# A change to a kernel

A Trainium2 kernel in Tile. Each change is traced through the code before it is run; then its result is given, and at the end why.

## The inputs

From the reference program:

~~~python
kernel_name = 'mk_rec_standalone_d1_rec_eca47e'
def setup_inputs(seed: int = 0):
    np.random.seed(seed)
    _w = jnp.asarray
    def _rec_inputs():
        import jax
        import jax.numpy as jnp
        _rk = jax.random.key(seed)
        r_x = -0.000520686 + 1.00062 * jax.random.normal(jax.random.fold_in(_rk, 1), (4096, 32, 16), jnp.float32)
        return r_x
    r_x = _rec_inputs()
    def _L0_rec_setup():
        import jax, jax.numpy as jnp
        import numpy as np
        EPS = 1e-05
        ROWS, FIELDS, EMB = (4096, 32, 16)
        def _batchnorm(h, gamma, beta):
            mean = jnp.mean(h, axis=(0, 2), keepdims=True)
            var = jnp.var(h, axis=(0, 2), keepdims=True)
            return (h - mean) * jax.lax.rsqrt(var + EPS) * gamma[None, :, None] + beta[None, :, None]
        def _cin_layer(out, x, W, b, gamma, beta):
            r, _, e = x.shape
            h = jnp.einsum('rne,rfe->rnfe', out, x).reshape(r, -1, e)
            h = jnp.einsum('rce,oc->roe', h, W) + b[None, :, None]
            return _batchnorm(h, gamma, beta)
        key = jax.random.key(seed)
        k = jax.random.split(key, 5)
        x = jax.random.normal(k[0], (ROWS, FIELDS, EMB), dtype=jnp.float32)
        W1 = jax.random.normal(k[1], (128, 1024), dtype=jnp.float32) * (1.0 / np.sqrt(1024))
        b1 = jax.random.normal(k[2], (128,), dtype=jnp.float32) * 0.01
        W2 = jax.random.normal(k[3], (128, 2048), dtype=jnp.float32) * (1.0 / np.sqrt(2048))
        b2 = jax.random.normal(k[4], (128,), dtype=jnp.float32) * 0.01
        g1 = jnp.ones((128,), jnp.float32)
        beta1 = jnp.zeros((128,), jnp.float32)
        g2 = jnp.ones((128,), jnp.float32)
        beta2 = jnp.zeros((128,), jnp.float32)
        return {'x': x, 'W1': W1, 'b1': b1, 'g1': g1, 'beta1': beta1, 'W2': W2, 'b2': b2, 'g2': g2, 'beta2': beta2}
    _L0_rec_all = _L0_rec_setup()
    _L0_rec_in = {k: v for k, v in _L0_rec_all.items() if k in ('W1', 'b1', 'g1', 'beta1', 'W2', 'b2', 'g2', 'beta2', )}
    del _L0_rec_all
    return {
        "r_x": r_x,
        "L0_rec_W1": _L0_rec_in["W1"],
        "L0_rec_b1": _L0_rec_in["b1"],
        "L0_rec_g1": _L0_rec_in["g1"],
        "L0_rec_beta1": _L0_rec_in["beta1"],
        "L0_rec_W2": _L0_rec_in["W2"],
        "L0_rec_b2": _L0_rec_in["b2"],
        "L0_rec_g2": _L0_rec_in["g2"],
        "L0_rec_beta2": _L0_rec_in["beta2"],
    }
~~~

## The kernel

This version passes the check below.

~~~python
from contextlib import ExitStack
import concourse.bass as bass
import concourse.tile as tile
from concourse import mybir
from concourse._compat import with_exitstack
FP = mybir.dt.float32
AF = mybir.ActivationFunctionType
ALU = mybir.AluOpType
AX = mybir.AxisListType
P = 128
ROWS, FIELDS, EMB = 4096, 32, 16
SITES = ROWS * EMB
T = 1024
NT = SITES // T
BLK = 512
NB = SITES // BLK
KEEP = 64
EPS = 1e-5
OFF_A, OFF_B, OFF_D = (1, 1), (0, 5), (18, -3)
XROWS = 50
SB = 8
def fields(off):
    return [
        (off[0] + (2 * gh + gl) * off[1] + i) % FIELDS
        for gh in range(2) for i in range(FIELDS) for gl in range(2)
    ]
def pairs():
    a, b, d = (fields(o) for o in (OFF_A, OFF_B, OFF_D))
    c = b[64:] + b[:64]
    return [list(zip(*xy)) for xy in ((a, b), (a, d), (c, d), (b, d))]
SQUARES = next(m for m, c in enumerate(pairs()) if any(n == f for n, f in c))
def segments(widths, t):
    c = 0
    for w in widths.get(t, [T]):
        yield c, w
        c += w
@with_exitstack
def tile_cin(ctx: ExitStack, tc: tile.TileContext, x, w1, w2, wl, bn, sel, out):
    nc = tc.nc
    const = ctx.enter_context(tc.tile_pool(name="const", bufs=1))
    dram = ctx.enter_context(tc.tile_pool(name="dram", bufs=1, space=bass.MemoryType.DRAM))
    psum = ctx.enter_context(tc.tile_pool(name="psum", bufs=3, space=bass.MemoryType.PSUM))
    psmall = ctx.enter_context(tc.tile_pool(name="psmall", bufs=1, space=bass.MemoryType.PSUM))
    w1_sb = const.tile([P, 4, P], FP, tag="w1", name="w1_sb")
    w1m_sb = const.tile([P, 4, P], FP, tag="w1m", name="w1m_sb")
    nc.scalar.dma_start(w1_sb, w1[0])
    nc.scalar.dma_start(w1m_sb, w1[1])
    bn_sb = const.tile([P, 6], FP, tag="bn", name="bn_sb")
    nc.scalar.dma_start(bn_sb, bn)
    b1, g1, beta1, b2, g2, beta2 = (bn_sb[:, k : k + 1] for k in range(6))
    wl_sb = const.tile([P, SB, P], FP, tag="wl", name="wl_sb")
    wlm_sb = const.tile([P, P], FP, tag="wlm", name="wlm_sb")
    wlh_sb = const.tile([P, P], FP, tag="wlh", name="wlh_sb")
    selm = const.tile([P, SB + 1], FP, tag="selm", name="selm")
    nc.scalar.dma_start(wlh_sb, bass.AP(wl.tensor, wl.offset, [[P, 16], [0, SB], [1, P]]))
    nc.scalar.dma_start(wlm_sb, bass.AP(wl.tensor, wl.offset + 16 * P, [[P, 16], [0, SB], [1, P]]))
    nc.scalar.dma_start(selm, sel[:, 4 * P :])
    w2_sb = const.tile([P, 16, P], FP, tag="w2", name="w2_sb")
    sel_sb = const.tile([KEEP, 4, P], FP, tag="sel", name="sel_sb")
    for m in range(4):
        if m == SQUARES:
            nc.vector.scalar_tensor_tensor(
                w1_sb[:, m, :], w1m_sb[:, m, :], selm[:, SB : SB + 1], w1_sb[:, m, :], ALU.mult, ALU.add
            )
        else:
            nc.vector.tensor_tensor(w1_sb[:, m, :], w1_sb[:, m, :], w1m_sb[:, m, :], ALU.add)
    nc.vector.tensor_tensor(wlh_sb, wlh_sb, wlm_sb, ALU.add)
    for g in range(SB):
        nc.vector.tensor_scalar(wl_sb[:, g, :], wlh_sb, selm[:, g : g + 1], None, ALU.mult)
    d1 = const.tile([P, ROWS], FP, tag="d1", name="d1")
    stats1 = const.tile([P, NB + 4, 6], FP, tag="stats1", name="stats1")
    def sums(ps, w, d, lo, row, stats, n):
        for k in range(0, w, BLK):
            e = min(k + BLK, w)
            nc.vector.bn_stats(stats[:, n, :], ps[:, k:e])
            n += 1
        nc.vector.tensor_reduce(
            d[lo:, row : row + w // EMB],
            ps[lo:, :w].rearrange("p (r e) -> p r e", e=EMB),
            AX.X,
            ALU.add,
        )
        return n
    def batchnorm(stats, n, bias, gamma, beta, l):
        mv = const.tile([P, 2], FP, tag=f"mv{l}", name=f"mv{l}")
        nc.vector.bn_aggr(mv, stats[:, :n, :].rearrange("p a b -> p (a b)"))
        ve = const.tile([P, 1], FP, tag=f"ve{l}", name=f"ve{l}")
        nc.vector.tensor_scalar(ve, mv[:, 1:2], EPS, None, ALU.add)
        sd = const.tile([P, 1], FP, tag=f"sd{l}", name=f"sd{l}")
        nc.scalar.activation(sd, ve, AF.Sqrt)
        mean = const.tile([P, 1], FP, tag=f"mean{l}", name=f"mean{l}")
        nc.vector.tensor_tensor(mean, mv[:, 0:1], bias, ALU.add)
        r = const.tile([P, 1], FP, tag=f"r{l}", name=f"r{l}")
        nc.vector.reciprocal(r, sd)
        c = const.tile([P, 1], FP, tag=f"c{l}", name=f"c{l}")
        nc.vector.tensor_scalar(c, r, r, ve, ALU.mult, ALU.mult)
        nc.vector.tensor_scalar(c, c, -0.5, 1.5, ALU.mult, ALU.add)
        ss = const.tile([P, 3], FP, tag=f"ss{l}", name=f"ss{l}")
        nc.vector.tensor_scalar(ss[:, 0:1], r, c, gamma, ALU.mult, ALU.mult)
        ms = const.tile([P, 1], FP, tag=f"ms{l}", name=f"ms{l}")
        nc.vector.tensor_tensor(ms, mean, ss[:, 0:1], ALU.mult)
        nc.vector.tensor_tensor(ss[:, 1:2], beta, ms, ALU.subtract)
        bs = const.tile([P, 1], FP, tag=f"bs{l}", name=f"bs{l}")
        nc.vector.scalar_tensor_tensor(bs, bias, ss[:, 0:1], ss[:, 1:2], ALU.mult, ALU.add)
        nc.vector.tensor_scalar(ss[:, 2:3], bs, float(EMB), None, ALU.mult)
        return ss
    WIDTHS1 = {0: [256, 256, 512], NT - 1: [512, 256, 256]}
    h = [dram.tile([KEEP, T], FP, tag=f"h{t}", name=f"h{t}") for t in range(NT)]
    n1 = 0
    with ExitStack() as l1:
        apool = l1.enter_context(tc.tile_pool(name="apool", bufs=3))
        xpool = l1.enter_context(tc.tile_pool(name="xpool", bufs=3))
        lpool = l1.enter_context(tc.tile_pool(name="lpool", bufs=2))
        zlpool = l1.enter_context(tc.tile_pool(name="zlpool", bufs=2))
        zpool = l1.enter_context(tc.tile_pool(name="zpool", bufs=4))
        kpool = l1.enter_context(tc.tile_pool(name="kpool", bufs=3))
        zls = {}
        def leftover(t, c0, w):
            l = lpool.tile([P, 2, T], FP, tag="l", name="l")
            for k in range(2):
                nc.sync.dma_start(
                    l[:, k, :w],
                    bass.AP(
                        x.tensor, x.offset + (t * XROWS + 16 * k) * T + c0, [[T, 16], [XROWS * T, SB], [1, w]]
                    ),
                )
            z = zls[t][1]
            nc.vector.tensor_tensor(z[:, c0 : c0 + w], l[:, 0, :w], l[:, 1, :w], ALU.mult)
        for t in range(NT):
            if t % SB == 0:
                zls = {t: (t, zlpool.tile([P, T], FP, tag="zl", name="zl"))}
            zl = zls[t - t % SB][1]
            for c0, w in segments(WIDTHS1, t):
                a = apool.tile([P, T], FP, tag="a", name="a")
                cbd = xpool.tile([P, 3, T], FP, tag="x", name="cbd")
                for dst, off in ((a[:, :w], OFF_A), (cbd[:, 1, :w], OFF_B), (cbd[:, 2, :w], OFF_D)):
                    for gh in range(2):
                        nc.sync.dma_start(
                            dst[KEEP * gh : KEEP * (gh + 1)],
                            bass.AP(
                                x.tensor,
                                x.offset + (t * XROWS + off[0] + 2 * gh * off[1]) * T + c0,
                                [[T, FIELDS], [off[1] * T, 2], [1, w]],
                            ),
                        )
                if t == 0:
                    leftover(t, c0, w)
                elif t % SB == 0:
                    leftover(t, 0, T)
                nc.scalar.copy(cbd[:KEEP, 0, :w], cbd[KEEP:, 1, :w])
                nc.scalar.copy(cbd[KEEP:, 0, :w], cbd[:KEEP, 1, :w])
                zs = []
                for one, two in ((a[:, :w], cbd[:, 1:3, :w]), (cbd[:, 2, :w], cbd[:, 0:2, :w])):
                    z = zpool.tile([P, 2, T], FP, tag="z", name="z")
                    nc.vector.tensor_tensor(
                        z[:, :, :w], one.unsqueeze(1).to_broadcast([P, 2, w]), two, ALU.mult
                    )
                    zs += [z[:, 0, :w], z[:, 1, :w]]
                ps = psum.tile([P, T], FP, tag="ps", name="ps")
                for k in range(0, w, BLK):
                    e = min(k + BLK, w)
                    for m in range(4):
                        nc.tensor.matmul(ps[:, k:e], w1_sb[:, m, :], zs[m][:, k:e], start=(m == 0), stop=False)
                    nc.tensor.matmul(
                        ps[:, k:e], wl_sb[:, t % SB, :], zl[:, c0 + k : c0 + e], start=False, stop=True
                    )
                kt = kpool.tile([KEEP, T], FP, tag="k", name="kt")
                nc.scalar.activation(kt[:, :w], ps[:KEEP, :w], AF.Identity, bias=b1[:KEEP])
                nc.scalar.dma_start(h[t][:, c0 : c0 + w], kt[:, :w])
                n1 = sums(ps, w, d1, KEEP, (t * T + c0) // EMB, stats1, n1)
            if t == 0:
                nc.scalar.dma_start(w2_sb, w2)
                nc.scalar.dma_start(sel_sb, sel[:KEEP, : 4 * P])
    ss1 = batchnorm(stats1, n1, b1, g1, beta1, 1)
    ps_ss = psmall.tile([P, 4, 2], FP, tag="ss", name="ps_ss")
    for i in range(4):
        nc.tensor.matmul(ps_ss[:, i, :], sel_sb[:, i, :], ss1[:KEEP, 0:2], start=True, stop=True)
    ssa = const.tile([P, 4, 2], FP, tag="ssa", name="ssa")
    nc.vector.tensor_copy(ssa, ps_ss)
    d2 = const.tile([P, ROWS], FP, tag="d2", name="d2")
    stats2 = const.tile([P, NB + 4, 6], FP, tag="stats2", name="stats2")
    n2 = 0
    WIDTHS2 = {0: [256, 256, 512], NT - 1: [512, 256, 256]}
    with ExitStack() as l2:
        bpool = l2.enter_context(tc.tile_pool(name="bpool", bufs=2))
        npool = l2.enter_context(tc.tile_pool(name="npool", bufs=10))
        zpool = l2.enter_context(tc.tile_pool(name="zpool2", bufs=4))
        for t in range(NT):
            for c0, w in segments(WIDTHS2, t):
                b = bpool.tile([P, 4, T], FP, tag="b", name="b")
                nc.sync.dma_start(
                    b[:, :, :w],
                    bass.AP(x.tensor, x.offset + t * XROWS * T + c0, [[0, 16], [T, FIELDS], [1, w]]),
                )
                ps = psum.tile([P, T], FP, tag="ps", name="ps")
                for i in range(4):
                    src = h[t][16 * i : 16 * (i + 1), c0 : c0 + w]
                    a = npool.tile([P, T], FP, tag="a", name="a")
                    nc.sync.dma_start(a[:, :w], src.unsqueeze(1).to_broadcast([16, 8, w]))
                    nc.scalar.activation(
                        a[:, :w], a[:, :w], AF.Identity, scale=ssa[:, i, 0:1], bias=ssa[:, i, 1:2]
                    )
                    for g in range(2):
                        z = zpool.tile([P, 2, T], FP, tag="z", name="z")
                        nc.vector.tensor_tensor(
                            z[:, :, :w],
                            a[:, :w].unsqueeze(1).to_broadcast([P, 2, w]),
                            b[:, 2 * g : 2 * g + 2, :w],
                            ALU.mult,
                        )
                        for j in range(2):
                            m = 4 * i + 2 * g + j
                            for k in range(0, w, BLK):
                                e = min(k + BLK, w)
                                nc.tensor.matmul(
                                    ps[:, k:e], w2_sb[:, m, :], z[:, j, k:e], start=(m == 0), stop=(m == 15)
                                )
                n2 = sums(ps, w, d2, 0, (t * T + c0) // EMB, stats2, n2)
            if t == 1:
                nc.gpsimd.tensor_scalar(
                    d1[KEEP:], d1[KEEP:], ss1[KEEP:, 0:1], ss1[KEEP:, 2:3], ALU.mult, ALU.add
                )
                nc.scalar.dma_start(out[:KEEP], d1[KEEP:])
    ss2 = batchnorm(stats2, n2, b2, g2, beta2, 2)
    Q = ROWS // 4
    for q in range(4):
        o = d2[:, q * Q : (q + 1) * Q]
        nc.vector.tensor_scalar(o, o, ss2[:, 0:1], ss2[:, 2:3], ALU.mult, ALU.add)
        (nc.sync if q % 2 == 0 else nc.scalar).dma_start(out[KEEP:, q * Q : (q + 1) * Q], o)
def kernel(**inputs):
    import numpy as np
    import concourse.bacc as bacc
    from concourse.bass_utils import run_bass_kernel_spmd
    x = np.asarray(inputs["r_x"])
    w1 = np.asarray(inputs["L0_rec_W1"])
    w2 = np.asarray(inputs["L0_rec_W2"])
    xt = x.reshape(NT, T // EMB, FIELDS, EMB).transpose(0, 2, 1, 3).reshape(NT, FIELDS, T)
    xt = np.concatenate([xt, xt[:, : XROWS - FIELDS]], axis=1)
    w1nf = w1.reshape(P, FIELDS, FIELDS).transpose(1, 2, 0)
    idx = np.array(pairs()).transpose(2, 1, 0)
    w1t = np.stack([w1nf[idx[0], idx[1]], w1nf[idx[1], idx[0]]])
    i = np.arange(16)
    wlt = np.stack([w1nf[i, i + 16], w1nf[i + 16, i]])
    w2t = np.ascontiguousarray(w2.reshape(P, 4, 16, 8, 4).transpose(2, 3, 1, 4, 0)).reshape(P, 16, P)
    bn = np.stack(
        [np.asarray(inputs[f"L0_rec_{k}"]) for k in ("b1", "g1", "beta1", "b2", "g2", "beta2")], axis=1
    )
    sel = np.zeros((P, 4 * P + SB + 1), np.float32)
    for i in range(4):
        for p in range(P):
            sel[16 * i + p // 8, i * P + p] = 1.0
    sel[np.arange(P), 4 * P + np.arange(P) % SB] = 1.0
    sel[:, 4 * P + SB] = [n != f for n, f in pairs()[SQUARES]]
    nc = bacc.Bacc("TRN2", target_bir_lowering=False, num_devices=1)
    arrays, args = {}, []
    for name, a in (("x", xt), ("w1", w1t), ("w2", w2t), ("wl", wlt), ("bn", bn), ("sel", sel)):
        a = np.ascontiguousarray(a)
        arrays[f"in_{name}"] = a
        args.append(
            nc.dram_tensor(f"in_{name}", a.shape, mybir.dt.from_np(a.dtype), kind="ExternalInput").ap()
        )
    out = nc.dram_tensor("out", (KEEP + P, ROWS), FP, kind="ExternalOutput").ap()
    with tile.TileContext(nc) as tc:
        tile_cin(tc, *args, out)
    r = run_bass_kernel_spmd(nc, [arrays], core_ids=[0])
    return np.ascontiguousarray(r.results[0]["out"].T)
~~~

## The check

Each version is built for the chip and then run in the instruction-level simulator with its race detector on. The run must end, and the outputs must be finite and agree with the reference within bounds. A version can fail by a data race, a semaphore race, a deadlock, NaN or inf, wrong values, a read of memory that it has not written, or a refusal by the build. The simulator fills memory that was never written with NaN and refuses most reads of bytes that still belong to an earlier tile. Tile gives a tile its slot at its first write; tiles of one tag take their slots in the order in which the code first writes them, while other ready work may be reordered; a deadlock over slots is found when the kernel is built.

## Change 1, to the kernel above

~~~diff
--- before.py
+++ after.py
@@ -4,6 +4,7 @@
 from concourse import mybir
 from concourse._compat import with_exitstack
 FP = mybir.dt.float32
+BF = mybir.dt.bfloat16
 AF = mybir.ActivationFunctionType
 ALU = mybir.AluOpType
 AX = mybir.AxisListType
@@ -13,12 +14,14 @@
 T = 1024
 NT = SITES // T
 BLK = 512
-NB = SITES // BLK
 KEEP = 64
 EPS = 1e-5
 OFF_A, OFF_B, OFF_D = (1, 1), (0, 5), (18, -3)
 XROWS = 50
 SB = 8
+PARTS = [(0, 3), (48, 3), (96, 2)]
+FIRST1, LAST1 = [512, 512], [512, 512]
+FIRST2, LAST2 = [256, 256, 512], [512, 256, 256]
 def fields(off):
     return [
         (off[0] + (2 * gh + gl) * off[1] + i) % FIELDS
@@ -29,204 +32,325 @@
     c = b[64:] + b[:64]
     return [list(zip(*xy)) for xy in ((a, b), (a, d), (c, d), (b, d))]
 SQUARES = next(m for m, c in enumerate(pairs()) if any(n == f for n, f in c))
-def segments(widths, t):
-    c = 0
-    for w in widths.get(t, [T]):
-        yield c, w
-        c += w
+def segments(first, last):
+    found = []
+    for t in range(NT):
+        c = 0
+        for w in first if t == 0 else last if t == NT - 1 else [T]:
+            found.append((t, c, w))
+            c += w
+    return found
+def blocks(w):
+    return [slice(k, min(k + BLK, w)) for k in range(0, w, BLK)]
 @with_exitstack
 def tile_cin(ctx: ExitStack, tc: tile.TileContext, x, w1, w2, wl, bn, sel, out):
     nc = tc.nc
     const = ctx.enter_context(tc.tile_pool(name="const", bufs=1))
     dram = ctx.enter_context(tc.tile_pool(name="dram", bufs=1, space=bass.MemoryType.DRAM))
-    psum = ctx.enter_context(tc.tile_pool(name="psum", bufs=3, space=bass.MemoryType.PSUM))
-    psmall = ctx.enter_context(tc.tile_pool(name="psmall", bufs=1, space=bass.MemoryType.PSUM))
-    w1_sb = const.tile([P, 4, P], FP, tag="w1", name="w1_sb")
-    w1m_sb = const.tile([P, 4, P], FP, tag="w1m", name="w1m_sb")
-    nc.scalar.dma_start(w1_sb, w1[0])
-    nc.scalar.dma_start(w1m_sb, w1[1])
-    bn_sb = const.tile([P, 6], FP, tag="bn", name="bn_sb")
-    nc.scalar.dma_start(bn_sb, bn)
-    b1, g1, beta1, b2, g2, beta2 = (bn_sb[:, k : k + 1] for k in range(6))
-    wl_sb = const.tile([P, SB, P], FP, tag="wl", name="wl_sb")
-    wlm_sb = const.tile([P, P], FP, tag="wlm", name="wlm_sb")
-    wlh_sb = const.tile([P, P], FP, tag="wlh", name="wlh_sb")
-    selm = const.tile([P, SB + 1], FP, tag="selm", name="selm")
-    nc.scalar.dma_start(wlh_sb, bass.AP(wl.tensor, wl.offset, [[P, 16], [0, SB], [1, P]]))
-    nc.scalar.dma_start(wlm_sb, bass.AP(wl.tensor, wl.offset + 16 * P, [[P, 16], [0, SB], [1, P]]))
-    nc.scalar.dma_start(selm, sel[:, 4 * P :])
-    w2_sb = const.tile([P, 16, P], FP, tag="w2", name="w2_sb")
-    sel_sb = const.tile([KEEP, 4, P], FP, tag="sel", name="sel_sb")
-    for m in range(4):
+    psum = ctx.enter_context(tc.tile_pool(name="psum", bufs=4, space=bass.MemoryType.PSUM))
+    xpool = ctx.enter_context(tc.tile_pool(name="xpool", bufs=4))
+    rpool = ctx.enter_context(tc.tile_pool(name="rpool", bufs=9))
+    ppool = ctx.enter_context(tc.tile_pool(name="ppool", bufs=2))
+    qpool = ctx.enter_context(tc.tile_pool(name="qpool", bufs=4))
+    zpool = ctx.enter_context(tc.tile_pool(name="zpool", bufs=5))
+    ctx.enter_context(tc.manual_schedule())
+    def ctile(name, shape, dtype=FP):
+        return const.tile(shape, dtype, tag=name, name=name)
+    def xat(t, row, col, dims):
+        return bass.AP(x.tensor, x.offset + (t * XROWS + row) * T + col, dims)
+    w1_sb = ctile("w1", [P, 4, P])
+    w1m_sb = ctile("w1m", [P, 4, P])
+    small = ctile("small", [P, 10 + SB])
+    w2_sb = ctile("w2", [P, 16, P])
+    sel_sb = ctile("sel", [KEEP, P + 8])
+    wl1_sb = ctile("wl1", [P, P], BF)
+    wl2_sb = ctile("wl2", [P, SB, P], BF)
+    d1 = const.tile([P, ROWS // 2], FP, tag="d", name="d1")
+    columns = [small[:, k : k + 1] for k in range(10 + SB)]
+    (b1, g1, beta1, b2, g2, beta2, unequal), part, mine = columns[:7], columns[7:10], columns[10:]
+    def pair_weights(m):
         if m == SQUARES:
             nc.vector.scalar_tensor_tensor(
-                w1_sb[:, m, :], w1m_sb[:, m, :], selm[:, SB : SB + 1], w1_sb[:, m, :], ALU.mult, ALU.add
+                w1_sb[:, m, :], w1m_sb[:, m, :], unequal, w1_sb[:, m, :], ALU.mult, ALU.add
             )
         else:
             nc.vector.tensor_tensor(w1_sb[:, m, :], w1_sb[:, m, :], w1m_sb[:, m, :], ALU.add)
-    nc.vector.tensor_tensor(wlh_sb, wlh_sb, wlm_sb, ALU.add)
-    for g in range(SB):
-        nc.vector.tensor_scalar(wl_sb[:, g, :], wlh_sb, selm[:, g : g + 1], None, ALU.mult)
-    d1 = const.tile([P, ROWS], FP, tag="d1", name="d1")
-    stats1 = const.tile([P, NB + 4, 6], FP, tag="stats1", name="stats1")
-    def sums(ps, w, d, lo, row, stats, n):
-        for k in range(0, w, BLK):
-            e = min(k + BLK, w)
-            nc.vector.bn_stats(stats[:, n, :], ps[:, k:e])
-            n += 1
+    def split(value, first, second, third, rest):
+        nc.scalar.copy(first, value)
+        nc.vector.tensor_tensor(rest, value, first, ALU.subtract)
+        yield
+        nc.scalar.copy(second, rest)
+        nc.vector.tensor_tensor(third, rest, second, ALU.subtract)
+        yield
+    def leftover_weights():
+        wl_sb = rpool.tile([P, T], FP, tag="r", name="wl")[:, : 4 * P].rearrange("p (a b c) -> p a b c", a=2, b=2)
+        nc.gpsimd.dma_start(wl_sb, wl)
+        yield
+        w = rpool.tile([P, T], FP, tag="r", name="wlw")[:, : 2 * P].rearrange("p (a c) -> p a c", a=2)
+        rest = rpool.tile([P, T], FP, tag="r", name="wlr")[:, : 2 * P].rearrange("p (a c) -> p a c", a=2)
+        p = qpool.tile([P, T], BF, tag="q", name="wlp")[:, : 6 * P].rearrange("p (k a c) -> p k a c", k=3, a=2)
+        nc.vector.tensor_tensor(w, wl_sb[:, :, 0, :], wl_sb[:, :, 1, :], ALU.add)
+        yield from split(w, p[:, 0], p[:, 1], p[:, 2], rest)
+        nc.vector.tensor_scalar(wl1_sb, p[:, 0, 0], part[0], None, ALU.mult)
+        for k in (1, 2):
+            nc.vector.scalar_tensor_tensor(wl1_sb, p[:, k, 0], part[k], wl1_sb, ALU.mult, ALU.add)
+        for g in range(SB):
+            nc.vector.tensor_scalar(wl2_sb[:, g, :], p[:, 2, 1], mine[g], None, ALU.mult)
+        yield
+    count = {}
+    def statistics(ps, w, stats):
+        for b in blocks(w):
+            n = count.get(id(stats), 0)
+            nc.vector.bn_stats(stats[:, n, :], ps[:, b])
+            count[id(stats)] = n + 1
+    def sums(d, row, h):
+        w = h.shape[1]
         nc.vector.tensor_reduce(
-            d[lo:, row : row + w // EMB],
-            ps[lo:, :w].rearrange("p (r e) -> p r e", e=EMB),
-            AX.X,
-            ALU.add,
-        )
-        return n
-    def batchnorm(stats, n, bias, gamma, beta, l):
-        mv = const.tile([P, 2], FP, tag=f"mv{l}", name=f"mv{l}")
-        nc.vector.bn_aggr(mv, stats[:, :n, :].rearrange("p a b -> p (a b)"))
-        ve = const.tile([P, 1], FP, tag=f"ve{l}", name=f"ve{l}")
+            d[:, row : row + w // EMB], h.rearrange("p (r e) -> p r e", e=EMB), AX.X, ALU.add
+        )
+    def batchnorm(stats, bias, gamma, beta, l, between):
+        mv, ve, sd, r, rg, c, mean = (
+            ctile(f"{n}{l}", [P, 2 if n == "mv" else 1]) for n in ("mv", "ve", "sd", "r", "rg", "c", "mean")
+        )
+        ss = ctile(f"ss{l}", [P, 3])
+        nc.vector.bn_aggr(mv, stats.rearrange("p a b -> p (a b)"))
         nc.vector.tensor_scalar(ve, mv[:, 1:2], EPS, None, ALU.add)
-        sd = const.tile([P, 1], FP, tag=f"sd{l}", name=f"sd{l}")
         nc.scalar.activation(sd, ve, AF.Sqrt)
-        mean = const.tile([P, 1], FP, tag=f"mean{l}", name=f"mean{l}")
-        nc.vector.tensor_tensor(mean, mv[:, 0:1], bias, ALU.add)
-        r = const.tile([P, 1], FP, tag=f"r{l}", name=f"r{l}")
+        nc.vector.tensor_scalar(mean, mv[:, 0:1], bias, -1.0, ALU.add, ALU.mult)
+        between()
         nc.vector.reciprocal(r, sd)
-        c = const.tile([P, 1], FP, tag=f"c{l}", name=f"c{l}")
         nc.vector.tensor_scalar(c, r, r, ve, ALU.mult, ALU.mult)
+        nc.vector.tensor_scalar(rg, r, gamma, None, ALU.mult)
         nc.vector.tensor_scalar(c, c, -0.5, 1.5, ALU.mult, ALU.add)
-        ss = const.tile([P, 3], FP, tag=f"ss{l}", name=f"ss{l}")
-        nc.vector.tensor_scalar(ss[:, 0:1], r, c, gamma, ALU.mult, ALU.mult)
-        ms = const.tile([P, 1], FP, tag=f"ms{l}", name=f"ms{l}")
-        nc.vector.tensor_tensor(ms, mean, ss[:, 0:1], ALU.mult)
-        nc.vector.tensor_tensor(ss[:, 1:2], beta, ms, ALU.subtract)
-        bs = const.tile([P, 1], FP, tag=f"bs{l}", name=f"bs{l}")
-        nc.vector.scalar_tensor_tensor(bs, bias, ss[:, 0:1], ss[:, 1:2], ALU.mult, ALU.add)
-        nc.vector.tensor_scalar(ss[:, 2:3], bs, float(EMB), None, ALU.mult)
+        nc.vector.tensor_tensor(ss[:, 0:1], rg, c, ALU.mult)
+        nc.vector.scalar_tensor_tensor(ss[:, 1:2], mean, ss[:, 0:1], beta, ALU.mult, ALU.add)
         return ss
-    WIDTHS1 = {0: [256, 256, 512], NT - 1: [512, 256, 256]}
     h = [dram.tile([KEEP, T], FP, tag=f"h{t}", name=f"h{t}") for t in range(NT)]
-    n1 = 0
-    with ExitStack() as l1:
-        apool = l1.enter_context(tc.tile_pool(name="apool", bufs=3))
-        xpool = l1.enter_context(tc.tile_pool(name="xpool", bufs=3))
-        lpool = l1.enter_context(tc.tile_pool(name="lpool", bufs=2))
-        zlpool = l1.enter_context(tc.tile_pool(name="zlpool", bufs=2))
-        zpool = l1.enter_context(tc.tile_pool(name="zpool", bufs=4))
-        kpool = l1.enter_context(tc.tile_pool(name="kpool", bufs=3))
-        zls = {}
-        def leftover(t, c0, w):
-            l = lpool.tile([P, 2, T], FP, tag="l", name="l")
-            for k in range(2):
+    segs = segments(FIRST1, LAST1)
+    N = len(segs)
+    stats1 = const.tile([P, sum(len(blocks(w)) for *_, w in segs), 6], FP, tag="stats", name="stats1")
+    xs, zs, pss, ls, ps3, qs, ds = {}, {}, {}, {}, {}, {}, {}
+    def load1(s):
+        t, c0, w = segs[s]
+        xt = xs[s] = xpool.tile([P, 4, T], FP, tag="x", name="xt")
+        for k, off in ((0, OFF_A), (2, OFF_B), (3, OFF_D)):
+            for gh in range(2):
                 nc.sync.dma_start(
-                    l[:, k, :w],
-                    bass.AP(
-                        x.tensor, x.offset + (t * XROWS + 16 * k) * T + c0, [[T, 16], [XROWS * T, SB], [1, w]]
-                    ),
+                    xt[KEEP * gh : KEEP * (gh + 1), k, :w],
+                    xat(t, off[0] + 2 * gh * off[1], c0, [[T, FIELDS], [off[1] * T, 2], [1, w]]),
                 )
-            z = zls[t][1]
-            nc.vector.tensor_tensor(z[:, c0 : c0 + w], l[:, 0, :w], l[:, 1, :w], ALU.mult)
-        for t in range(NT):
-            if t % SB == 0:
-                zls = {t: (t, zlpool.tile([P, T], FP, tag="zl", name="zl"))}
-            zl = zls[t - t % SB][1]
-            for c0, w in segments(WIDTHS1, t):
-                a = apool.tile([P, T], FP, tag="a", name="a")
-                cbd = xpool.tile([P, 3, T], FP, tag="x", name="cbd")
-                for dst, off in ((a[:, :w], OFF_A), (cbd[:, 1, :w], OFF_B), (cbd[:, 2, :w], OFF_D)):
-                    for gh in range(2):
-                        nc.sync.dma_start(
-                            dst[KEEP * gh : KEEP * (gh + 1)],
-                            bass.AP(
-                                x.tensor,
-                                x.offset + (t * XROWS + off[0] + 2 * gh * off[1]) * T + c0,
-                                [[T, FIELDS], [off[1] * T, 2], [1, w]],
-                            ),
-                        )
-                if t == 0:
-                    leftover(t, c0, w)
-                elif t % SB == 0:
-                    leftover(t, 0, T)
-                nc.scalar.copy(cbd[:KEEP, 0, :w], cbd[KEEP:, 1, :w])
-                nc.scalar.copy(cbd[KEEP:, 0, :w], cbd[:KEEP, 1, :w])
-                zs = []
-                for one, two in ((a[:, :w], cbd[:, 1:3, :w]), (cbd[:, 2, :w], cbd[:, 0:2, :w])):
-                    z = zpool.tile([P, 2, T], FP, tag="z", name="z")
-                    nc.vector.tensor_tensor(
-                        z[:, :, :w], one.unsqueeze(1).to_broadcast([P, 2, w]), two, ALU.mult
+    def load_leftover(t, c0, w):
+        ls[t, c0] = [rpool.tile([P, T], FP, tag="r", name="l") for _ in range(2)]
+        for k, l in enumerate(ls[t, c0]):
+            nc.sync.dma_start(l[:, :w], xat(t, 16 * k, c0, [[XROWS * T, SB], [T, 16], [1, w]]))
+    def leftover(t, c0, w):
+        if t not in ps3:
+            ps3[t] = ppool.tile([P, 3, T], BF, tag="p3", name="p3")
+        p3 = ps3[t][:, :, c0 : c0 + w]
+        l, m = (one[:, :w] for one in ls.pop((t, c0)))
+        nc.vector.tensor_tensor(l, l, m, ALU.mult)
+        yield from split(l, p3[:, 0], p3[:, 1], p3[:, 2], m)
+    def spread(s):
+        t, c0, w = segs[s]
+        q = qs[s] = qpool.tile([P, T], BF, tag="q", name="q")
+        g = 16 * (t % SB)
+        for k, (row, copies) in enumerate(PARTS):
+            src = ps3[t - t % SB][g : g + 16, k, c0 : c0 + w]
+            nc.sync.dma_start(
+                q[row : row + 16 * copies, :w], src.unsqueeze(1).to_broadcast([16, copies, w])
+            )
+    def turn(s):
+        xt, w = xs[s], segs[s][2]
+        nc.scalar.copy(xt[:KEEP, 1, :w], xt[KEEP:, 2, :w])
+        nc.scalar.copy(xt[KEEP:, 1, :w], xt[:KEEP, 2, :w])
+    def products1(s):
+        xt, w = xs.pop(s), segs[s][2]
+        zs[s] = []
+        for u, (one, two) in enumerate(((0, slice(2, 4)), (3, slice(1, 3)))):
+            z = zpool.tile([P, 2, T], FP, tag="z", name="z")
+            if s == 0:
+                for k in range(2):
+                    pair_weights(2 * u + k)
+                    nc.vector.tensor_tensor(z[:, k, :w], xt[:, one, :w], xt[:, two, :w][:, k, :], ALU.mult)
+            else:
+                nc.vector.tensor_tensor(
+                    z[:, :, :w], xt[:, one, :w].unsqueeze(1).to_broadcast([P, 2, w]), xt[:, two, :w], ALU.mult
+                )
+            zs[s] += [z[:, 0, :], z[:, 1, :]]
+    def matmul1(s):
+        ps = pss[s] = psum.tile([P, T], FP, tag="ps", name="ps")
+        for b in blocks(segs[s][2]):
+            for m, z in enumerate(zs[s]):
+                nc.tensor.matmul(ps[:, b], w1_sb[:, m, :], z[:, b], start=(m == 0), stop=False)
+        del zs[s]
+    def matmul1_leftover(s):
+        t, c0, w = segs[s]
+        ps, q, p3 = pss[s], qs.pop(s), ps3[t - t % SB][:, 2, c0 : c0 + w]
+        for b in blocks(w):
+            nc.tensor.matmul(ps[:, b], wl1_sb, q[:, b], start=False, stop=False)
+            nc.tensor.matmul(ps[:, b], wl2_sb[:, t % SB, :], p3[:, b], start=False, stop=True)
+    def finish1(s):
+        t, c0, w = segs[s]
+        ps = pss.pop(s)
+        statistics(ps, w, stats1)
+        kt = rpool.tile([P, T], FP, tag="r", name="kt")
+        nc.scalar.activation(kt[:KEEP, :w], ps[:KEEP, :w], AF.Identity, bias=b1[:KEEP])
+        nc.gpsimd.dma_start(h[t][:, c0 : c0 + w], kt[:KEEP, :w])
+        half, odd = t // 2, t % 2
+        if not odd and c0 == 0:
+            ds[half] = rpool.tile([P, T], FP, tag="r", name="dt")
+        nc.scalar.activation(
+            ds[half][KEEP * odd : KEEP * (odd + 1), c0 : c0 + w], ps[KEEP:, :w], AF.Identity, bias=b1[KEEP:]
+        )
+    def sums1(s):
+        t, c0, w = segs[s]
+        if t % 2 and c0 + w == T:
+            sums(d1, t // 2 * (T // EMB), ds.pop(t // 2))
+    segs2 = segments(FIRST2, LAST2)
+    N2 = len(segs2)
+    bs, rs = {}, {}
+    def load2(s):
+        t, c0, w = segs2[s]
+        bs[s] = xpool.tile([P, 4, T], FP, tag="x", name="b")
+        nc.sync.dma_start(bs[s][:, :, :w], xat(t, 0, c0, [[0, 16], [T, FIELDS], [1, w]]))
+        for i in range(4):
+            r = rs[s, i] = rpool.tile([P, T], FP, tag="r", name="r")
+            src = h[t][16 * i : 16 * (i + 1), c0 : c0 + w]
+            nc.sync.dma_start(r[:, :w], src.unsqueeze(1).to_broadcast([16, 8, w]))
+    one = ctile("one", [P, 1])
+    nc.vector.memset(one, 1.0)
+    nc.scalar.activation(one, one, AF.Sqrt)
+    nc.gpsimd.dma_start(w1_sb[:, 0, :], w1[0, :, 0, :])
+    nc.gpsimd.dma_start(w1m_sb[:, 0, :], w1[1, :, 0, :])
+    nc.gpsimd.dma_start(w1_sb[:, 1:, :], w1[0, :, 1:, :])
+    nc.gpsimd.dma_start(w1m_sb[:, 1:, :], w1[1, :, 1:, :])
+    nc.gpsimd.dma_start(small, bn)
+    weights = leftover_weights()
+    next(weights)
+    lead = len(FIRST1)
+    load1(0)
+    load_leftover(*segs[0])
+    load1(1)
+    load_leftover(*segs[1])
+    turn(0)
+    products1(0)
+    parts = [leftover(*segs[s]) for s in range(lead)]
+    for _ in range(3):
+        next(weights, None)
+        next(parts[0], None)
+    spread(0)
+    turn(1)
+    products1(1)
+    list(parts[1])
+    spread(1)
+    load1(2)
+    turn(2)
+    parts = iter(())
+    for s in range(N):
+        t, c0, w = segs[s]
+        if s + 3 < N:
+            load1(s + 3)
+        if t % SB == 2 and t + 6 < NT:
+            load_leftover(t + 6, 0, T)
+            parts = leftover(t + 6, 0, T)
+        if s >= 1 and s + 2 < N:
+            spread(s + 2)
+        if s == 0:
+            spread(2)
+        if 12 <= t < 20:
+            m = 2 * (t - 12)
+            nc.sync.dma_start(w2_sb[:, m : m + 2, :], w2[:, m : m + 2, :])
+        if t == 20:
+            nc.sync.dma_start(sel_sb, sel)
+        if s == N - 2:
+            load2(0)
+        if s >= 1 and s + 2 < N:
+            turn(s + 2)
+        if s >= 1 and s + 1 < N:
+            products1(s + 1)
+        if t % SB in (3, 4, 5):
+            next(parts, None)
+        matmul1(s)
+        if s + 1 == lead:
+            for k in range(lead):
+                matmul1_leftover(k)
+        elif s >= lead:
+            matmul1_leftover(s)
+        if s >= 1:
+            finish1(s - 1)
+            sums1(s - 1)
+    finish1(N - 1)
+    ss1 = batchnorm(stats1, b1, g1, beta1, 1, lambda: sums1(N - 1))
+    ssm = ctile("ssm", [KEEP, 4, 2])
+    nc.vector.tensor_tensor(
+        ssm,
+        ss1[:KEEP, 0:2].unsqueeze(1).to_broadcast([KEEP, 4, 2]),
+        sel_sb[:, P:].rearrange("p (i k) -> p i k", k=2),
+        ALU.mult,
+    )
+    ps_ss = psum.tile([P, T], FP, tag="ps", name="ps_ss")
+    nc.tensor.matmul(ps_ss[:, :8], sel_sb[:, :P], ssm.rearrange("p i k -> p (i k)"), start=True, stop=True)
+    ssa = ctile("ssa", [P, 4, 2])
+    nc.vector.tensor_copy(ssa.rearrange("p i k -> p (i k)"), ps_ss[:, :8])
+    def normalize(s, i):
+        r, w = rs[s, i], segs2[s][2]
+        nc.scalar.activation(r[:, :w], r[:, :w], AF.Identity, scale=ssa[:, i, 0:1], bias=ssa[:, i, 1:2])
+    def unit2(s, i, g):
+        w = segs2[s][2]
+        ps, r, b = pss[s], rs[s, i], bs[s]
+        z = zpool.tile([P, 2, T], FP, tag="z", name="z")
+        nc.vector.tensor_tensor(
+            z[:, :, :w], r[:, :w].unsqueeze(1).to_broadcast([P, 2, w]), b[:, 2 * g : 2 * g + 2, :w], ALU.mult
+        )
+        for j in range(2):
+            m = 4 * i + 2 * g + j
+            for k in blocks(w):
+                nc.tensor.matmul(ps[:, k], w2_sb[:, m, :], z[:, j, k], start=(m == 0), stop=(m == 15))
+    def sums2(s):
+        t, c0, w = segs2[s]
+        sums(d2, (t * T + c0) // EMB, pss.pop(s)[:, :w])
+    for i in range(4):
+        normalize(0, i)
+    for s in range(N2):
+        pss[s] = psum.tile([P, T], FP, tag="ps", name="ps")
+        if s + 1 < N2:
+            load2(s + 1)
+        for i in range(4):
+            for g in range(2):
+                unit2(s, i, g)
+            if s + 1 < N2:
+                normalize(s + 1, i)
+            if i == 1 and s >= 1:
+                if s == 1:
+                    d2 = const.tile([P, ROWS], FP, tag="d2", name="d2")
+                    stats2 = const.tile(
+                        [P, sum(len(blocks(w)) for *_, w in segs2), 6], FP, tag="stats", name="stats2"
                     )
-                    zs += [z[:, 0, :w], z[:, 1, :w]]
-                ps = psum.tile([P, T], FP, tag="ps", name="ps")
-                for k in range(0, w, BLK):
-                    e = min(k + BLK, w)
-                    for m in range(4):
-                        nc.tensor.matmul(ps[:, k:e], w1_sb[:, m, :], zs[m][:, k:e], start=(m == 0), stop=False)
-                    nc.tensor.matmul(
-                        ps[:, k:e], wl_sb[:, t % SB, :], zl[:, c0 + k : c0 + e], start=False, stop=True
+                statistics(pss[s - 1], segs2[s - 1][2], stats2)
+                sums2(s - 1)
+            if s == 0 and i == 0:
+                direct = ctile("direct", [P, 2])
+                for odd in range(2):
+                    to = slice(KEEP * odd, KEEP * (odd + 1))
+                    nc.vector.tensor_copy(direct[to, 0:1], ss1[KEEP:, 0:1])
+                    nc.vector.tensor_scalar(direct[to, 1:2], ss1[KEEP:, 1:2], float(EMB), None, ALU.mult)
+                nc.gpsimd.tensor_scalar(d1, d1, direct[:, 0:1], direct[:, 1:2], ALU.mult, ALU.add)
+                for odd in range(2):
+                    nc.gpsimd.dma_start(
+                        out[:KEEP].rearrange("p (t o r) -> p t o r", o=2, r=T // EMB)[:, :, odd, :],
+                        d1[KEEP * odd : KEEP * (odd + 1)].rearrange("p (t r) -> p t r", r=T // EMB),
                     )
-                kt = kpool.tile([KEEP, T], FP, tag="k", name="kt")
-                nc.scalar.activation(kt[:, :w], ps[:KEEP, :w], AF.Identity, bias=b1[:KEEP])
-                nc.scalar.dma_start(h[t][:, c0 : c0 + w], kt[:, :w])
-                n1 = sums(ps, w, d1, KEEP, (t * T + c0) // EMB, stats1, n1)
-            if t == 0:
-                nc.scalar.dma_start(w2_sb, w2)
-                nc.scalar.dma_start(sel_sb, sel[:KEEP, : 4 * P])
-    ss1 = batchnorm(stats1, n1, b1, g1, beta1, 1)
-    ps_ss = psmall.tile([P, 4, 2], FP, tag="ss", name="ps_ss")
-    for i in range(4):
-        nc.tensor.matmul(ps_ss[:, i, :], sel_sb[:, i, :], ss1[:KEEP, 0:2], start=True, stop=True)
-    ssa = const.tile([P, 4, 2], FP, tag="ssa", name="ssa")
-    nc.vector.tensor_copy(ssa, ps_ss)
-    d2 = const.tile([P, ROWS], FP, tag="d2", name="d2")
-    stats2 = const.tile([P, NB + 4, 6], FP, tag="stats2", name="stats2")
-    n2 = 0
-    WIDTHS2 = {0: [256, 256, 512], NT - 1: [512, 256, 256]}
-    with ExitStack() as l2:
-        bpool = l2.enter_context(tc.tile_pool(name="bpool", bufs=2))
-        npool = l2.enter_context(tc.tile_pool(name="npool", bufs=10))
-        zpool = l2.enter_context(tc.tile_pool(name="zpool2", bufs=4))
-        for t in range(NT):
-            for c0, w in segments(WIDTHS2, t):
-                b = bpool.tile([P, 4, T], FP, tag="b", name="b")
-                nc.sync.dma_start(
-                    b[:, :, :w],
-                    bass.AP(x.tensor, x.offset + t * XROWS * T + c0, [[0, 16], [T, FIELDS], [1, w]]),
-                )
-                ps = psum.tile([P, T], FP, tag="ps", name="ps")
-                for i in range(4):
-                    src = h[t][16 * i : 16 * (i + 1), c0 : c0 + w]
-                    a = npool.tile([P, T], FP, tag="a", name="a")
-                    nc.sync.dma_start(a[:, :w], src.unsqueeze(1).to_broadcast([16, 8, w]))
-                    nc.scalar.activation(
-                        a[:, :w], a[:, :w], AF.Identity, scale=ssa[:, i, 0:1], bias=ssa[:, i, 1:2]
-                    )
-                    for g in range(2):
-                        z = zpool.tile([P, 2, T], FP, tag="z", name="z")
-                        nc.vector.tensor_tensor(
-                            z[:, :, :w],
-                            a[:, :w].unsqueeze(1).to_broadcast([P, 2, w]),
-                            b[:, 2 * g : 2 * g + 2, :w],
-                            ALU.mult,
-                        )
-                        for j in range(2):
-                            m = 4 * i + 2 * g + j
-                            for k in range(0, w, BLK):
-                                e = min(k + BLK, w)
-                                nc.tensor.matmul(
-                                    ps[:, k:e], w2_sb[:, m, :], z[:, j, k:e], start=(m == 0), stop=(m == 15)
-                                )
-                n2 = sums(ps, w, d2, 0, (t * T + c0) // EMB, stats2, n2)
-            if t == 1:
-                nc.gpsimd.tensor_scalar(
-                    d1[KEEP:], d1[KEEP:], ss1[KEEP:, 0:1], ss1[KEEP:, 2:3], ALU.mult, ALU.add
-                )
-                nc.scalar.dma_start(out[:KEEP], d1[KEEP:])
-    ss2 = batchnorm(stats2, n2, b2, g2, beta2, 2)
-    Q = ROWS // 4
-    for q in range(4):
-        o = d2[:, q * Q : (q + 1) * Q]
+    statistics(pss[N2 - 1], segs2[-1][2], stats2)
+    ss2 = batchnorm(stats2, b2, g2, beta2, 2, lambda: sums2(N2 - 1))
+    bs2 = ctile("bs2", [P, 1])
+    nc.vector.scalar_tensor_tensor(bs2, b2, ss2[:, 0:1], ss2[:, 1:2], ALU.mult, ALU.add)
+    nc.vector.tensor_scalar(ss2[:, 2:3], bs2, float(EMB), None, ALU.mult)
+    c = 0
+    for q, n in enumerate((256, 768, 1024, 1024, 1024)):
+        o = d2[:, c : c + n]
         nc.vector.tensor_scalar(o, o, ss2[:, 0:1], ss2[:, 2:3], ALU.mult, ALU.add)
-        (nc.sync if q % 2 == 0 else nc.scalar).dma_start(out[KEEP:, q * Q : (q + 1) * Q], o)
+        (nc.sync if q % 2 == 0 else nc.scalar).dma_start(out[KEEP:, c : c + n], o)
+        c += n
 def kernel(**inputs):
     import numpy as np
     import concourse.bacc as bacc
@@ -239,18 +363,23 @@
     w1nf = w1.reshape(P, FIELDS, FIELDS).transpose(1, 2, 0)
     idx = np.array(pairs()).transpose(2, 1, 0)
     w1t = np.stack([w1nf[idx[0], idx[1]], w1nf[idx[1], idx[0]]])
-    i = np.arange(16)
-    wlt = np.stack([w1nf[i, i + 16], w1nf[i + 16, i]])
+    p = np.arange(P)
+    i1 = np.concatenate([np.repeat(np.arange(16), copies) for _, copies in PARTS])
+    k1 = np.concatenate([np.tile(np.arange(copies), 16) for _, copies in PARTS])
+    wlt = np.stack([np.stack([w1nf[i, i + 16], w1nf[i + 16, i]], axis=1) for i in (i1, p % 16)], axis=1)
     w2t = np.ascontiguousarray(w2.reshape(P, 4, 16, 8, 4).transpose(2, 3, 1, 4, 0)).reshape(P, 16, P)
+    rows = np.zeros((P, 4 + SB), np.float32)
+    rows[:, 0] = [n != f for n, f in pairs()[SQUARES]]
+    rows[p, 1 + k1] = 1.0
+    rows[p, 4 + p // 16] = 1.0
     bn = np.stack(
         [np.asarray(inputs[f"L0_rec_{k}"]) for k in ("b1", "g1", "beta1", "b2", "g2", "beta2")], axis=1
     )
-    sel = np.zeros((P, 4 * P + SB + 1), np.float32)
-    for i in range(4):
-        for p in range(P):
-            sel[16 * i + p // 8, i * P + p] = 1.0
-    sel[np.arange(P), 4 * P + np.arange(P) % SB] = 1.0
-    sel[:, 4 * P + SB] = [n != f for n, f in pairs()[SQUARES]]
+    bn = np.concatenate([bn, rows], axis=1)
+    n = np.arange(KEEP)
+    sel = np.zeros((KEEP, P + 8), np.float32)
+    sel[:, :P] = n[:, None] % 16 == p // 8
+    sel[:, P:] = n[:, None] // 16 == np.arange(8) // 2
     nc = bacc.Bacc("TRN2", target_bir_lowering=False, num_devices=1)
     arrays, args = {}, []
     for name, a in (("x", xt), ("w1", w1t), ("w2", w2t), ("wl", wlt), ("bn", bn), ("sel", sel)):
~~~

### Trace

1. The diff in order.
 - Constants: `BF`, `PARTS` and the width lists are new; `NB` goes.
 - `segments` becomes a flat list; `blocks(w)` gives slices of at most 512.
 - Pools: one set for both layers: `psum` 4, `xpool` 4, `rpool` 9, `ppool` 2, `qpool` 4, `zpool` 5; `tc.manual_schedule()` is entered.
 - Leftover pairs: split into three bf16 parts and spread by `spread` into `q`, with weights `wl1_sb` and `wl2_sb`.
 - `batchnorm`: bias folded differently, with a `between` hook.
 - Layer 1: a software pipeline of `load1`, `turn`, `products1`, `matmul1`, `matmul1_leftover`, `finish1`, `sums1`; d1 is packed to [128, 2048].
 - Scale and shift spread: one matmul on `ssm`.
 - Layer 2: `load2`, `normalize`, `unit2`, `sums2`; `stats2` shares tag `stats`.
 - Output and host arrays: reshaped to match.

2. Space. Pools per partition: x 4·16384 = 65536, r 9·4096 = 36864, p3 2·6144 = 12288, q 4·2048 = 8192, z 5·8192 = 40960; sum 163840. Const: w1 and w1m 4096, small 96, w2 8192, sel 544, wl1 256, wl2 2048, d 8192, stats 3136, d2 16384; sum 42944. About 21 small tags at 32 bytes add 672. The total is 207456 bytes. The Trainium skill's page on SBUF gives about 208 KiB usable on trn2, which is 212992; about 5.5 KiB remain. PSUM: 4 tiles of 4 KiB fill exactly 16 KiB, and `ps_ss` uses the same tag.

3. Segments. `segs` is (0,0,512), (0,512,512), (1,0,1024) … (62,0,1024), (63,0,512), (63,512,512), so N = 66. Blocks: 2 + 124 + 2 = 128, the size of `stats1`. `segs2` has N2 = 68 and 3 + 124 + 3 = 130 blocks, the size of `stats2`. Both bn_aggr calls read entire tiles, and `statistics` fills each slot once: `count` is keyed by two objects that both stay alive.

4. Leftover weights. `wlt` is [128, 2, 2, 128]: a chooses i1 or p%16, b the two orders; it fits `wl_sb`. The first `next(weights)` issues the DMA; three more reach add plus first split, second split, then wl1/wl2. The loop `for _ in range(3)` gives exactly three. `small` has 18 columns and `bn` is 6 + 12 = 18; column 6 is `unequal`, 7–9 `part`, 10–17 `mine`. The multipliers are 0 or 1, so accumulation in bf16 `wl1_sb` is exact: only one term per row is nonzero.

5. Does the part product cover all nine terms? `PARTS` puts z part 0 on rows 0–47 with 3 copies, part 1 on 48–95 with 3, part 2 on 96–127 with 2. Row order is j·copies+copy; `i1` repeats j and `k1` tiles the copy, which is the weight part. That yields eight of nine. The ninth, part 2 by part 2, is `wl2_sb[:, t % SB, :]` against `p3[:, 2]`, masked by p//16 == g. The load `[[XROWS * T, SB], [T, 16], [1, w]]` puts tile g on partitions 16g..16g+15, agreeing with `g = 16 * (t % SB)`. Values come out at near fp32 precision.

6. `spread` is a new SBUF source: dim 0 is 16 partitions, dim 1 step 0, dim 2 step 1. Does a later dim step partitions? The skill's DMA page warns that later dims stay inside the row, but step 0 does stay. The destination keeps dim 0 of 48 or 32 partitions. All 128 rows of `q` are written before the matmul reads them. Dtypes are equal, so the sync queue does no cast.

7. Prologue slots. r tiles: wl, l0 pair, l1 pair, w, rest: 7 of 9. q: wlp, q0, q1, q2: 4 of 4; q3 at s=1 needs wlp, whose last reader was already issued in the prologue. z: z0 and z1 pairs take 4; at s=1 `products1(2)` takes the fifth and one of z0, whose matmuls were issued at s=0.

8. Loop s=0: load1(3), spread(2), matmul1(0). s=1: load1(4), spread(3), turn(3), products1(2), matmul1(1), leftovers 0 and 1, finish1(0). x: load1(4) takes x0, last read by products1(0). Middle s=11, t=10: load_leftover(16), then `next(parts)` at t=11, 12 and 13 (two suffice). `spread` for t=16 comes at t=14, after that. `ps3[16]` is first written at t=11 over `ps3[0]`, last read by the t=7 matmul. Any slot wait points to earlier code, so no cycle forms. Last: load2(0) at s=64 takes an x slot while only x65 is live, and 4 r slots; then kt63, dt, kt64, kt65 make 8. Layer 2 holds 4 + 4 r tiles.

9. PSUM groups. Each block is one bank for full widths; start on m = 0, then the leftover pair without start, stop on the last. For segments 0 and 1 the leftovers come at s=1 on separate tiles, so no other start touches those banks in between. Mixed fp32 and bf16 matmuls add into fp32, each with matching operands. bn_stats and ACT reads of one bank belong to one tile and are serialised by Tile.

10. d1. `ds[half]` is allocated at even t with c0 = 0, filled on rows 0–63 by t even and 64–127 by t odd, and summed when odd and c0+w == 1024. For t=63 that is `sums1(65)`, called by `between`. Bias is included, so the result is sum·scale + 16·shift, and `direct` holds exactly these on both halves, copied from `ss1[KEEP:]`. The output view `(t o r)` with o = odd restores row order. Partition starts 0 and 64 are legal.

11. batchnorm. mean = −(mv+bias); ss1 column 1 = beta − (mv+bias)·scale. kt contains bias, so `ssa` applies directly. Layer 2 sums lack the bias; `bs2` adds b2·scale before the factor 16. Column 2 of ss2 is written before its read.

12. Spread matmul. out[p,(i,k)] sums n with n%16 == p//8 and n//16 == i, giving channel 16i + p//8, the old `sel` result. sel arrives at t=20, w2 in pairs over t=12..19: m = 0..14, all 16 slices.

13. Layer 2 order: `d2` and `stats2` are made at s=1, i=1, before use; tag `stats` is released by bn_aggr of layer 1. `sums2(67)` runs in `between`. Output chunks 256+768+3·1024 = 4096. Products keep order (a,b), (a,d), (c,d), (b,d) with slots 0:A, 1:C, 2:B, 3:D.

14. Pairs of weights: `pair_weights` m=0..3 all run in products1(0), before matmul1(0). The body of `manual_schedule` is not printed; its keeping of code order is what step 8 assumes.

15. Weighing: no fault has been followed to a failure. The riskiest new access is the broadcast read in `spread` of `ps3` across reused slots; `src.unsqueeze(1).to_broadcast([16, copies, w])`, issued after the split, closes it. The forecast is that the version passes, with residual doubt on the unseen scheduler mode and the narrow space.

Verdict before the run: it passes the check (chance of passing: 82 in 100).

### Result

The version passed the check.

## Why change 1 passed

A near version was refused by the build:

~~~text
ValueError: Not enough space for pool "zpool" with 48 kb per partition, max_allocated=0 in MemoryType.SB. There was 45.25 kb per partition left
  Pool allocated at kernel.py:55
  line 393, in kernel: tile_cin(tc, *args, out)
~~~

From that version to this one:

~~~diff
--- before.py
+++ after.py
@@ -53,5 +53,5 @@
     ppool = ctx.enter_context(tc.tile_pool(name="ppool", bufs=2))
     qpool = ctx.enter_context(tc.tile_pool(name="qpool", bufs=4))
-    zpool = ctx.enter_context(tc.tile_pool(name="zpool", bufs=6))
+    zpool = ctx.enter_context(tc.tile_pool(name="zpool", bufs=5))
     ctx.enter_context(tc.manual_schedule())
     def ctile(name, shape, dtype=FP):
~~~

The near version broke on SBUF space: one set of pools now serves both layers and stays open beside `const`. The line that keeps it legal is `zpool = ctx.enter_context(tc.tile_pool(name="zpool", bufs=5))`. A `z` tile is `[P, 2, T]` in fp32, 8192 bytes per partition, so five slots take 40 KiB.

The near version differs only in `bufs=6`. Six slots need 48 KiB, the figure in the message, which also gives "45.25 kb per partition left". The shortfall is 2.75 KiB; with five slots, 5.25 KiB remain.

The deciding rule, that all SBUF pools open together must fit in a partition, comes from the message. The Trainium skill's page on SBUF supplies the limit, about 208 KiB usable on trn2.

Five slots also suffice for the pipeline. Each segment of layer 1 uses two `z` tiles, and `products1(s + 1)` is written before `matmul1(s)`, so four are in use at once. At s=1, `products1(2)` takes the fifth slot and one whose matmuls were issued at s=0. The pass agrees that no slot wait closes a cycle; fewer slots were not run.

Values hold because eight of the nine part products come from `wl1_sb` and the ninth from `wl2_sb`.

The trace in hindsight. The forecast was right. Step 2 decided it: pools of 163840 bytes and constants of 42944 plus 672 recount to 207456.

Its "about 5.5 KiB remain" is inexact: 212992 − 207456 is 5536 bytes, or 5.41 KiB, and the message implies 5.25 KiB, 160 bytes less. The gap is unexplained by the printed lines; the conclusion stands. The final step named the broadcast in `spread` as the riskiest access, while the near version broke on space.

The other counts hold: 66 and 68 segments, 128 and 130 blocks, eight `rpool` tiles at the hand-over.

Steps 8 and 14 rested on the unprinted `tc.manual_schedule()`. The pass settles, for the check, that this order builds without deadlock and that the space suffices.

To carry over. When a change keeps the pools of two phases open together, add every pool and constant in bytes per partition against the SBUF limit, and check that the slot count which fits still covers the tiles the pipeline has in use at once.
